# A change to a kernel

A Trainium2 kernel in raw Bass. Each change is traced through the code before it is run; then its result is given, and at the end why.

## The inputs

From the reference program:

~~~python
kernel_name = 'mk_cond_seq_d2_seqx_r8_2ebdb4'
~~~

The reference program's inputs, by name, type and shape:

~~~text
x: float32 [8, 128, 144]
cond_1152: float32 [8, 144]
L0_cond_W_qkv: float32 [144, 432]
L0_cond_b_qkv: float32 [432]
L0_cond_W_proj: float32 [144, 144]
L0_cond_b_proj: float32 [144]
L0_cond_W_fc1: float32 [144, 576]
L0_cond_b_fc1: float32 [576]
L0_cond_W_fc2: float32 [576, 144]
L0_cond_b_fc2: float32 [144]
L0_cond_W_ada: float32 [144, 864]
L0_cond_b_ada: float32 [864]
L1_cond_qkv_w: float32 [144, 432]
L1_cond_qkv_b: float32 [432]
L1_cond_out_w: float32 [144, 144]
L1_cond_out_b: float32 [144]
L1_cond_w1: float32 [144, 576]
L1_cond_b1: float32 [576]
L1_cond_w2: float32 [576, 144]
L1_cond_b2: float32 [144]
L1_cond_ada_w: float32 [144, 864]
L1_cond_ada_b: float32 [864]
~~~

## The kernel

This version passes the check below. Parts that the changes do not touch are left out, as marked.

~~~python
import concourse.bass as bass
from concourse import mybir
from contextlib import ExitStack
def dit_two_blocks(nc, x, cond_t, w_ada, w_qkv, w_proj, w_fc1, w_fc2, marks, out):
    F32 = mybir.dt.float32
    F32R = mybir.dt.float32r
    ALU = mybir.AluOpType
    ACT = mybir.ActivationFunctionType
    AX = mybir.AxisListType
    B, T, C = x.shape
    L = w_qkv.shape[0]
    P = 128
    H = 16
    D = C // H
    R = C - P
    F = w_fc1.shape[2]
    MT = -(-F // P)
    FR = F - (MT - 1) * P
    HP = P // 4
# ... lines 20 to 22 left out
    BANK = 512
# ... lines 24 to 27 left out
    ADA = 6 * C
    AC = ADA // 4
    LO_R, HI_R, ONES, LO_A = C, C + R, C + 2 * R, 2 * P
    MAX_HI, MAX_LO = 3 * D, 3 * D + 1
    ctx = ExitStack()
    with ctx:
        def sb(name, shape, dt=F32):
            return ctx.enter_context(nc.sbuf_tensor(name, shape, dt))
        def sem(name):
            return ctx.enter_context(nc.semaphore(name))
        X = sb("X", [P, B, C])
        MOD1 = sb("MOD1", [P, B, 3 * C])
        MOD2 = sb("MOD2", [P, B, 3 * C])
        consts = sb("consts", [P, P + 1])
        ident, low_row = consts[:, 0:P], consts[:, P:P + 1]
        ident_r = sb("ident_r", [P, P], F32R)
        cT = sb("cT", [P, 2, B])
        ce = sb("ce", [P, 2, B])
        cr = sb("cr", [P, 2, B])
        cs = sb("cs", [P, 2, HP])
        wada = sb("wada", [P, L, 2, ADA])
        ada = sb("ada", [P, L, AC])
        raw_q = sb("raw_q", [P, 2, 3 * C])
        wq = sb("wq", [P, 3, 3 * C], F32R)
        raw_1 = sb("raw_1", [P, 2, MT * P])
        w1 = sb("w1", [P, 3, MT * P], F32R)
        split_hi = sb("split_hi", [P, MT * P], F32R)
        split_lo = sb("split_lo", [P, MT * P])
        w2 = sb("w2", [P, MT, C])
        wp = sb("wp", [P, 2, C])
        bst = sb("bst", [P, 2, 6])
        mv = sb("mv", [P, 2, 2])
        veps = sb("veps", [P, 2])
# ... lines 61 to 66 stand in the diff
        h1m = sb("h1m", [P, 2, C])
        hf = sb("hf", [P, 2, C])
        HS = sb("HS", [P, 2, 3 * P], F32R)
        HT = sb("HT", [P, 3, T], F32R)
        HTM = sb("HTM", [P, NG, 3, GB * T], F32R)
        QK = sb("QK", [P, 3, 2, H * HP], F32R)
        V = sb("V", [P, 4, H * HP])
# ... lines 74 to 79 left out
        warm = sb("warm", [P, BANK], F32R)
# ... lines 81 to 85 left out
        GE = sb("GE", [P, NG, MT, GB * T])
        S1 = ctx.enter_context(nc.psum_tensor("S1", [P, 2 * BANK], F32))
        S2 = ctx.enter_context(nc.psum_tensor("S2", [P, 2 * BANK], F32))
# ... lines 89 to 96 stand in the diff
        wada_rest_in = [sem(f"wada{i}_rest_in") for i in range(L)]
        raw_q_in = sem("raw_q_in")
# ... lines 99 to 106 stand in the diff
        ada_out = [sem(f"ada{i}_out") for i in range(L)]
        dve_step = sem("dve_step")
        pool_step = sem("pool_step")
        cleared = sem("cleared")
        warm_ready = sem("warm_ready")
        wp_cleared = sem("wp_cleared")
        pool_cleared = sem("pool_cleared")
        dve_cleared = sem("dve_cleared")
# ... lines 115 to 118 left out
        ada_ready = sem("ada_ready")
        masked = sem("masked")
        wq_hi = sem("wq_hi")
        wq_ready = sem("wq_ready")
        w1_hi = sem("w1_hi")
        w1_ready = sem("w1_ready")
        stats_done = sem("stats_done")
        scaled = sem("scaled")
        rstd_done = sem("rstd_done")
        h_ready = sem("h_ready")
        hs_hi = sem("hs_hi")
        hs_lo = sem("hs_lo")
        t1_done = sem("t1_done")
        ht_evac = sem("ht_evac")
        qkv_done = sem("qkv_done")
# ... lines 134 to 160 left out
        def fc2_bank(l, b):
            return b7 if l == L - 1 and b % 2 else b4
        def s1_bank(b, half):
            return S2 if b == 0 and half == 1 else S1
        def heads(ap):
            return ap.rearrange("p (h r) -> p h r", r=HP)
        def by_row(ap):
            return ap.rearrange("p (g j r) -> p j g r", r=HP, g=G)
        FIRST, LAST = -3, B + 1
        def norms(i):
            if i < B - 4:
                return [i + 3]
# ... lines 173 to 178 stand in the diff
        @block.sync
        def _(sp):
            def load(to, frm, s):
                sp.dma_start(to, frm).then_inc(s, 16)
            def load_split(raw, w, l, n, s):
                load(raw[:, 0, 0:n], w[l, 0:P, :], s)
                load(raw[0:w.shape[1] - P, 1, 0:n], w[l, P:, :], s)
            def load_ada(l, half):
                cols = slice(half * 3 * C, (half + 1) * 3 * C)
                load(wada[:, l, 0, cols], w_ada[l, 0:P, cols], wada_in[2 * l + half])
            def store_ada(l):
                sp.wait_ge(ada_ready, l + 1)
                load(ada_dram[l, :, :].rearrange("b (g c) -> g b c", g=4), ada[:, l, :], ada_out[l])
            def load_mods(mod, l, b0, b1, half, s):
                load(mod[:, b0:b1, :],
                     ada_dram[l, b0:b1, half * 3 * C:(half + 1) * 3 * C].partition_broadcast(P), s)
# ... lines 195 to 200 stand in the diff
                    sp.wait_ge(proj_done, B * l)
                else:
                    sp.wait_ge(wp_cleared, 1)
                load(wp[:, 0, :], w_proj[l, 0:P, :], wp_in)
                load(wp[0:R + 1, 1, :], w_proj[l, P:C + 1, :], wp_in)
            def load_fc1(l):
                if l > 0:
                    sp.wait_ge(w1_ready, l)
                load_split(raw_1, w_fc1, l, F, raw_1_in)
            def load_fc2(l):
                if l > 0:
                    sp.wait_ge(fc2_done, B * l)
                load(w2[:, 0:MT - 1, :], w_fc2[l, 0:(MT - 1) * P, :].rearrange("(m p) c -> p m c", p=P), w2_in)
                load(w2[0:FR + 1, MT - 1, :], w_fc2[l, (MT - 1) * P:F + 1, :], w2_in)
            def load_mod1(l):
                sp.wait_ge(ada_out[l], 16)
# ... lines 217 to 224 stand in the diff
            def load_mod2(l, pair):
                if l > 0 and pair == 0:
# ... lines 227 to 245 stand in the diff
            load_fc1(0)
            load_proj(0)
            for l in range(L):
                for b in range(B):
                    sp.wait_ge(kt_evac, B * l + b + 1)
# ... lines 251 to 261 left out
            for b in range(B):
                sp.wait_ge(x2_done, B * (L - 1) + b + 1)
                load(out[b, :, :], X[:, b, :], out_done)
            sp.wait_ge(out_done, 16 * B)
        @block.gpsimd
        def _(pool):
            steps, masks = [0], [0]
            def link(ins):
                steps[0] += 1
                ins.then_inc(pool_step, 1)
                pool.wait_ge(pool_step, steps[0])
            def low_weights(l, part, raw, w, n, hi, ready):
                pieces = [slice(c, min(c + P, n)) for c in range(0, n, P)]
                if part == 0:
                    pool.wait_ge(hi, 2 * l + 1)
                    for c in pieces:
                        last = nc.gpsimd.tensor_scalar(split_lo[:, c], split_hi[:, c].bitcast(F32), low_row, 1.0,
                                                       ALU.mult, ALU.mult)
                    last.then_inc(masked, 1)
                elif part == 1:
                    masks[0] += 1
                    pool.wait_ge(masked, masks[0])
                    for c in pieces:
                        nc.gpsimd.tensor_tensor(w[:, 2, c], raw[:, 1, c], split_lo[:, c], ALU.subtract)
                else:
                    pool.wait_ge(hi, 2 * l + 2)
# ... lines 288 to 293 stand in the diff
                nc.gpsimd.tensor_tensor(rstd[:, q % 2:q % 2 + 1], veps[:, q % 2:q % 2 + 1], mhalf[:],
                                        ALU.pow).then_inc(rstd_done, 1)
            def modulate(q, l, b):
                k = slice(q % 2, q % 2 + 1)
# ... lines 298 to 307 stand in the diff
                hs, h = HS[:, q % 2, :], hf[:, q % 2, :]
                pool.wait_ge(hs_hi, q + 1)
                nc.gpsimd.tensor_tensor(hs[:, LO_A:LO_A + P], h[:, 0:P], hs[:, 0:P].bitcast(F32), ALU.subtract)
                nc.gpsimd.tensor_tensor(hs[:, LO_R:LO_R + R], h[:, P:C], hs[:, P:C].bitcast(F32), ALU.subtract)
                nc.gpsimd.tensor_copy(hs[:, HI_R:HI_R + R], hs[:, P:C].bitcast(F32)).then_inc(hs_lo, 1)
            def add_residual(n, b):
                pool.wait_ge(mul_done, n + 1)
                nc.gpsimd.tensor_tensor(X[:, b, :], X[:, b, :], tmp[:, n % 2, :], ALU.add).then_inc(x1_done, 1)
            def slot(l, i):
                q0, n = 2 * B * l, B * l + i
                for q in norms(i):
                    inv_std(q0 + q)
                for q in norms(i):
                    if q < B:
                        modulate(q0 + q, l, q)
                if 2 <= i < 5:
                    low_weights(l, i - 2, raw_1, w1, MT * P, w1_hi, w1_ready)
                if 6 <= i < 9 and l + 1 < L:
                    low_weights(l + 1, i - 6, raw_q, wq, 3 * C, wq_hi, wq_ready)
                for q in norms(i):
# ... lines 328 to 344 stand in the diff
                    for i in range(FIRST, 0):
                        slot(l + 1, i)
# ... lines 347 to 354 stand in the diff
            def high_part(q):
                act.wait_ge(h_ready, q + 1)
                if q >= 2:
                    act.wait_ge(t1_done, q - 1)
                nc.scalar.copy(HS[:, q % 2, 0:C], hf[:, q % 2, :]).then_inc(hs_hi, 1)
            def evac_ht(q, n):
                act.wait_ge(t1_done, q + 1)
                if n > 0:
                    act.wait_ge(qkv_done, n)
                nc.scalar.copy(HT[:].rearrange("p k t -> p (k t)"), b5[:, 0:3 * T]).then_inc(ht_evac, 1)
            def split_qkv(n):
                act.wait_ge(qkv_done, n + 1)
                if n >= 3:
                    act.wait_ge(t3_done, n - 2)
                if n >= 4:
                    act.wait_ge(pv_done[1], n - 3)
                for k, slot in ((0, 0), (1, D)):
                    src = b5[:, k * C:(k + 1) * C].rearrange("p (h d) -> p h d", d=D)
                    dst = heads(QK[:, n % 3, k, :])[:, :, slot:slot + 2 * D].rearrange("p h (s d) -> p h s d", d=D)
                    nc.scalar.copy(dst, src.unsqueeze(2).broadcast_to([P, H, 2, D]))
                nc.scalar.copy(heads(V[:, n % 4, :])[:, :, 0:D],
                               b5[:, 2 * C:3 * C].rearrange("p (h d) -> p h d", d=D)).then_inc(split_done, 1)
            def evac_q1(n):
                act.wait_ge(tq_done, n + 1)
                if n >= 2:
                    act.wait_ge(s1_done[1], n - 1)
                nc.scalar.copy(Q1T[:, n % 2, :], b7[:]).then_inc(q1_evac, 1)
            def evac_q2(n):
# ... lines 383 to 385 left out
                nc.scalar.copy(Q2T[:], b6[:]).then_inc(q2_evac, 1)
# ... lines 387 to 392 left out
            def evac_ot(n):
# ... lines 394 to 396 left out
                nc.scalar.copy(OT[:], b7[:, 0:2 * T]).then_inc(ot_evac, 1)
            def evac_o(n):
# ... lines 399 to 401 left out
                nc.scalar.copy(oT[:].rearrange("p k t -> p (k t)"), b4[:, 0:2 * T]).then_inc(o_evac, 1)
            def evac_htm(q, n):
# ... lines 404 to 407 left out
                nc.scalar.copy(HTM[:, g, :, c:c + T],
                               b5[:, 0:3 * T].rearrange("p (k t) -> p k t", k=3)).then_inc(ht_evac, 1)
            def gelu(gg, g, m):
# ... lines 411 to 413 left out
                rows = P if m < MT - 1 else FR
                nc.scalar.activation(GE[0:rows, g, m, :], fc1_bank[(MT * g + m) % 4][0:rows, :],
                                     ACT.Gelu_apprx_tanh).then_inc(gelu_done, 1)
            def finish_ada(l):
                act.wait_ge(ada_mm, l + 1)
                nc.scalar.copy(ada[:, l, :], ada_bank[l][:, 0:AC]).then_inc(ada_ready, 1)
            def slot(l, i):
                q0, n0 = 2 * B * l, B * l
                for q in transposes(i)[0:1]:
                    if q < B:
                        evac_ht(q0 + q, n0 + q)
                    else:
# ... lines 426 to 434 stand in the diff
                    high_weights(i - 1, l, raw_1, w1, MT * P, raw_1_in, w1_hi)
                if i in (6, 7) and l + 1 < L:
                    if i == 6:
                        act.wait_ge(qkv_done, n0 + B)
                    high_weights(i - 6, l + 1, raw_q, wq, 3 * C, raw_q_in, wq_hi)
                if 0 <= i - 1 < B:
                    exp_half(n0 + i - 1, 0)
                if 0 <= i + 2 < B:
                    split_qkv(n0 + i + 2)
                if l + 1 < L and i == B - 1:
                    finish_ada(l + 1)
                if 0 <= i - 2 < B:
# ... lines 447 to 453 stand in the diff
                if 0 <= i < B:
                    evac_q2(n0 + i)
                if 0 <= i - 1 < B:
                    evac_ot(n0 + i - 1)
                for q in split_norms(i)[1]:
                    high_part(q0 + q)
                for q in transposes(i)[1:]:
                    evac_htm(q0 + q, n0 + q - B)
# ... lines 462 to 480 stand in the diff
                q0, n0 = 2 * B * l + B, B * l
                gelu(NG * l, 0, 3)
                high_part(q0 + B - 1)
# ... lines 484 to 486 left out
                for m in range(MT):
                    gelu(NG * l + 1, 1, m)
                    if l + 1 < L and m - 3 in range(FIRST, 0):
                        slot(l + 1, m - 3)
        @block.vector
        def _(dve):
            steps = [0]
            def link(ins):
                steps[0] += 1
                ins.then_inc(dve_step, 1)
                dve.wait_ge(dve_step, steps[0])
            def norm_stats(q, b):
                if q >= 2:
                    dve.wait_ge(h_ready, q - 1)
                link(nc.vector.bn_stats(bst[:, q % 2, :], X[:, b, :]))
                nc.vector.bn_aggr(mv[:, q % 2, :], bst[:, q % 2, :]).then_inc(stats_done, 1)
            def scale_mlp(q, l, b):
                dve.wait_ge(stats_done, q + 1)
                dve.wait_ge(mod2_in[b // 2], 16 * (l + 1))
                nc.vector.scalar_tensor_tensor(out=h1m[:, q % 2, :], in0=X[:, b, :], scalar=mv[:, q % 2, 0:1],
                                               in1=MOD2[:, b, C:2 * C],
                                               op0=ALU.subtract, op1=ALU.mult).then_inc(scaled, 1)
            def shift_mlp(q, l, b):
                dve.wait_ge(scaled, B * l + b + 1)
                dve.wait_ge(rstd_done, q + 1)
                dve.wait_ge(h_ready, q)
                dve.wait_ge(hs_lo, q - 1)
# ... lines 514 to 528 stand in the diff
                dve.wait_ge(hs_hi, q + 1)
                dve.wait_ge(hs_lo, q)
                nc.vector.tensor_tensor(hs[:, LO_A:LO_A + P], h[:, 0:P], hs[:, 0:P].bitcast(F32), ALU.subtract)
                nc.vector.tensor_tensor(hs[:, LO_R:LO_R + R], h[:, P:C], hs[:, P:C].bitcast(F32), ALU.subtract)
                nc.vector.tensor_copy(hs[:, HI_R:HI_R + R], hs[:, P:C].bitcast(F32)).then_inc(hs_lo, 1)
# ... lines 534 to 544 stand in the diff
                    v = heads(QK[:, n % 3, k, :])
                    last = nc.vector.tensor_tensor(v[:, :, slot:slot + D],
                                                   b5[:, k * C:(k + 1) * C].rearrange("p (h d) -> p h d", d=D),
                                                   v[:, :, D:2 * D].bitcast(F32), ALU.subtract)
                last.then_inc(lo_done, 1)
            def evac_kt(n):
                dve.wait_ge(tk_done, n + 1)
                if n >= 3:
                    dve.wait_ge(s2_done[1], n - 2)
                nc.vector.tensor_copy(KT[:, n % 3, :], b6[:]).then_inc(kt_evac, 1)
            def neg_max(b, n, half):
                dve.wait_ge(s1_done[half], n + 1)
                if n >= 2:
                    dve.wait_ge(nm_done, n - 1)
                nc.vector.tensor_reduce(nm[:, n % 2, half * H // 2:(half + 1) * H // 2],
                                        s1_bank(b, half)[:].rearrange("p (h t) -> p h t", t=T), AX.X, ALU.max,
                                        negate=True).then_inc(max_done[half], 1)
            def split_max(n):
                v = by_row(QK[:, n % 3, 0, :])
                m = nm[:, n % 2, :].rearrange("p (j g) -> p j g", g=G).unsqueeze(3)
                dve.wait_ge(max_done[1], n + 1)
                link(nc.vector.tensor_copy(v[:, :, :, MAX_HI:MAX_HI + 1], m))
                nc.vector.tensor_tensor(v[:, :, :, MAX_LO:MAX_LO + 1], m, v[:, :, :, MAX_HI:MAX_HI + 1].bitcast(F32),
                                        ALU.subtract).then_inc(nm_done, 1)
            def normalise(n):
                v = b4[:, 0:2 * T].rearrange("p (a r) -> p a r", r=HP)[:, :, 0:2 * ODD].rearrange(
# ... lines 571 to 573 left out
                link(nc.vector.reciprocal(r, v[:, :, :, D:D + 1]))
                if n > 0:
                    dve.wait_ge(t5_done, n)
                nc.vector.tensor_tensor(o[:, 0:C].rearrange("p (a k d) -> p a k d", d=D, k=2), v[:, :, :, 0:D],
                                        r.broadcast_to([P, H // 2, 2, D]), ALU.mult).then_inc(norm_done, 1)
            def gate(n, b):
# ... lines 580 to 582 left out
                nc.vector.tensor_tensor(tmp[:, n % 2, :], b4[:, 2 * T:2 * T + C], MOD1[:, b, 2 * C:3 * C],
                                        ALU.mult).then_inc(mul_done, 1)
            def residual2(l, b):
                n = B * l + b
                dve.wait_ge(fc2_done, n + 1)
                nc.vector.tensor_tensor(tmp2[:, n % 2, :], fc2_bank(l, b)[:, 0:C], MOD2[:, b, 2 * C:3 * C],
                                        ALU.mult).then_inc(mul2_done, 1)
                dve.wait_ge(mul2_done, n + 1)
                nc.vector.tensor_tensor(X[:, b, :], X[:, b, :], tmp2[:, n % 2, :], ALU.add).then_inc(x2_done, 1)
            def stats(l, q):
                n = B * l
# ... lines 594 to 600 stand in the diff
            def slot(l, i):
# ... lines 602 to 616 stand in the diff
                    if q >= B:
                        scale_mlp(q0 + q, l, q - B)
                        shift_mlp(q0 + q, l, q - B)
                if l > 0 and i == 0:
                    residual2(l - 1, GB)
                if 0 <= i + 2 < B:
                    low_qk(n + 2)
                if 0 <= i and i + 1 < B:
                    neg_max(i + 1, n + 1, 0)
                if l > 0 and i in (0, 1):
                    residual2(l - 1, GB + 2 * i + 1)
                for q in split_norms(i)[1]:
                    scale_mlp(q0 + q, l, q - B)
                    shift_mlp(q0 + q, l, q - B)
                if 0 <= i - 2 < B:
# ... lines 632 to 645 stand in the diff
            link(nc.vector.reciprocal(cr[:], ce[:]))
# ... lines 647 to 666 stand in the diff
                low_part(2 * B * (l + 1) - 1)
                if l + 1 < L:
                    residual2(l, 0)
                    stats(l + 1, 0)
                    for i in range(FIRST, 0):
                        slot(l + 1, i)
# ... lines 673 to 676 left out
        def _(pe):
            def keep_warm(bank, times):
                for _ in range(times):
                    nc.tensor.matmul(bank[:], warm[:, 0:P], warm[:], start=True, stop=True)
            def transpose_h(q):
                pe.wait_ge(hs_lo, q + 1)
                for k in range(3):
                    last = nc.tensor.transpose(b5[:, k * T:(k + 1) * T].bitcast(F32R),
                                               HS[:, q % 2, k * P:(k + 1) * P], ident_r[:])
                last.then_inc(t1_done, 1)
# ... lines 687 to 692 stand in the diff
                pairs = ((0, 0), (0, 1), (1, 2), (2, 0))
                for k, (h, w) in enumerate(pairs):
                    last = nc.tensor.matmul(b5[:, 0:3 * C], HT[:, h, :], wq[:, w, :], start=(k == 0), stop=(k == 3))
                last.then_inc(qkv_done, 1)
            def transpose_k(l, b, n):
                pe.wait_ge(lo_done, n + 1)
                if b >= 2:
# ... lines 700 to 707 stand in the diff
                last.then_inc(tk_done, 1)
            def transpose_q(b, n):
                if b >= 3:
# ... lines 711 to 716 stand in the diff
                last.then_inc(tq_done, 1)
            def rows_of(half, k, rows=HP):
                return slice(HP * (2 * half + k), HP * (2 * half + k) + rows)
# ... lines 720 to 733 left out
            def first_scores(n):
                if n == 0:
                    pe.wait_ge(ada_ready, 1)
                else:
                    pe.wait_ge(gelu_done, MT * NG * (n // B))
                    pe.wait_ge(max_done[1], n)
                pe.wait_ge(kt_evac, n + 1)
                pe.wait_ge(q1_evac, n + 1)
                for g in range(G):
                    for half in range(2):
                        max_scores(0, n, half, g)
# ... lines 745 to 768 left out
            def transpose_q2(b, n):
                pe.wait_ge(kt_evac, n + 2 if b + 1 < B else n + 1)
                keep_warm(b6, 2)
# ... lines 772 to 776 left out
            def values(b, n, half):
# ... lines 778 to 783 left out
                for k in range(2):
                    for g in range(G):
                        j = 2 * half + k
                        h, p = G * g + j, G * j + g
                        last = nc.tensor.matmul(b7[HP * g:HP * (g + 1), half * T:(half + 1) * T],
                                                V[:, n % 4, HP * h - ODD * k:HP * (h + 1) - ODD * k],
                                                Pr[:, p * T:(p + 1) * T], start=(k == 0), stop=(k == 1))
                last.then_inc(pv_done[half], 1)
            def transpose_ot(l, b, n):
# ... lines 793 to 795 left out
                elif l > 0:
                    pe.wait_ge(mul2_done, n)
                for half in range(2):
                    by_half = b4[:, 0:2 * T].rearrange("p (g a r) -> p a g r", a=2, r=HP)
                    last = nc.tensor.transpose(by_half[:, half, :, :], OT[:, half * T:(half + 1) * T], ident)
                last.then_inc(t4_done, 1)
            def transpose_o(n):
                pe.wait_ge(norm_done, n + 1)
                for k in range(2):
                    last = nc.tensor.transpose(b4[:, k * T:(k + 1) * T], o[:, k * P:(k + 1) * P], ident)
                last.then_inc(t5_done, 1)
            def project(l, b, n):
# ... lines 808 to 810 left out
                for k in range(2):
                    last = nc.tensor.matmul(b4[:, 2 * T:2 * T + C], oT[:, k, :], wp[:, k, :],
                                            start=(k == 0), stop=(k == 1))
                last.then_inc(proj_done, 1)
            def fc1(l, g, m):
# ... lines 816 to 821 left out
                elif k == 0:
                    pe.wait_ge(max_done[1], B * (l + 1))
                elif k == 2:
                    pe.wait_ge(exp_done[1], B * (l + 1))
                pairs = ((0, 0), (0, 2), (1, 0), (2, 1))
                for s, (w, h) in enumerate(pairs):
                    last = nc.tensor.matmul(fc1_bank[k % 4], w1[:, w, m * P:(m + 1) * P], HTM[:, g, h, :],
                                            start=(s == 0), stop=(s == 3))
                last.then_inc(fc1_done, 1)
            def fc2(l, b, n):
# ... lines 832 to 835 left out
                elif l < L - 1:
                    pe.wait_ge(mul2_done, n)
                elif b >= 2:
                    pe.wait_ge(mul2_done, n - 1)
                c = (b % GB) * T
                for m in range(MT):
                    if b % GB == 0:
                        pe.wait_ge(gelu_done, MT * (NG * l + g) + m + 1)
                    rows = P if m < MT - 1 else FR + 1
# ... lines 845 to 850 stand in the diff
                pe.wait_ge(wada_rest_in[l], 16)
                for k, rows in enumerate((P, R + 2)):
                    for g in range(4):
                        last = nc.tensor.matmul(ada_bank[l][HP * g:HP * (g + 1), 0:AC], cs[0:rows, k, :],
                                                wada[0:rows, l, k, AC * g:AC * (g + 1)],
                                                start=(k == 0), stop=(k == 1))
                last.then_inc(ada_mm, 1)
            def slot(l, i):
# ... lines 859 to 861 left out
                for q in transposes(i)[0:1]:
                    if 1 <= q <= B:
                        pe.wait_ge(lo_done, n - i + q)
                    elif q > 0 or l > 0:
                        pe.wait_ge(ht_evac, q0 + q)
                    if l + 1 < L and i == B:
                        pe.wait_ge(ada_ready, l + 2)
                    transpose_h(q0 + q)
                if 0 <= i + 1 < B:
# ... lines 871 to 886 stand in the diff
                if l > 0 and i == 0:
                    fc2(l - 1, GB, n - B + GB)
                if i == B:
                    pair_x(i, n)
                if i == LAST:
# ... lines 892 to 898 left out
                if i > 0 and 0 <= i + 2 < B:
                    qkv(l, i + 2, q0 + i + 2, n + 2)
# ... lines 901 to 918 left out
                    transpose_h(q0 + q)
                if 0 <= i - 1 < B:
# ... lines 921 to 938 stand in the diff
                q0, n0 = 2 * B * l, B * l
                pe.wait_ge(ht_evac, q0 + 2 * B - 2)
# ... lines 941 to 949 left out
                if l + 1 < L:
                    slot(l + 1, -2)
                    fc2(l, 3, n0 + 3)
                    slot(l + 1, -1)
# ... lines 954 to 960 left out
def kernel(**inputs):
# ... lines 962 to 965 left out
    def by_layer(names, rows):
        return np.stack([np.concatenate(rows(np.asarray(inputs[w]), np.asarray(inputs[b])[None, :])) for w, b in names])
# ... lines 968 to 979 left out
    marks = np.zeros((128, 129), np.float32)
    marks[:, 0:128] = np.eye(128, dtype=np.float32)
    marks[2 * rest:3 * rest, 128] = 1.0
    marks[3 * rest + 1, 128] = 1.0
    arrays = {
        "x": x,
        "cond_t": np.ascontiguousarray(np.asarray(inputs["cond_1152"]).T),
# ... lines 987 to 991 left out
        "marks": marks,
# ... lines 993 to 1000 left out
~~~

## The check

Each version is built for the chip and then run in the instruction-level simulator with its race detector on. The run must end, and the outputs must be finite and agree with the reference within bounds. A version can fail by a data race, a semaphore race, a deadlock, NaN or inf, wrong values, a read of memory that it has not written, or a refusal by the build. The simulator fills memory that was never written with NaN and refuses most reads of bytes that still belong to an earlier tile. The race detector takes semaphore waits and drains, with what follows from them, as order. Queue order serves between TensorE's matmuls and transposes, except in the row-tile case below; on another engine it does not order a compute instruction's write after an earlier compute instruction's read, whatever the distance. It also counts as data races, when nothing orders them, two engines on one PSUM bank and 32-partition quadrant, reads included; two matmuls from different row tiles of one tiling mode into one bank and quadrant; and two Pool instructions in which different Q7 cores both read or both write the same 16 partitions, the cores being counted from each operand's start partition. A wait on an engine's compute instruction covers its earlier compute instructions. Most reads of SBUF or PSUM bytes last written under another tensor's name are refused, padding included.

## Change 1, to the kernel above

~~~diff
--- before.py
+++ after.py
@@ -61,6 +61,7 @@
         rstd = sb("rstd", [P, 2])
         shift0 = sb("shift0", [P, 2])
         mhalf = sb("mhalf", [P, 1])
+        neg_low = sb("neg_low", [P, 1])
         table = sb("table", [P, 1])
         h1 = sb("h1", [P, C])
         h2 = sb("h2", [P, C])
@@ -89,8 +90,9 @@
         b4, b5, b6, b7 = (ctx.enter_context(nc.psum_tensor(f"bank{i}", [P, BANK], F32)) for i in (4, 5, 6, 7))
         fc1_bank = [S1[:, 0:BANK], S1[:, BANK:], S2[:, 0:BANK], S2[:, BANK:]]
         ada_bank = [fc1_bank[0], b5]
+        first_mods_bank = [b6, b7, b4]
         ada_dram = nc.dram_tensor("ada_scratch", (L, HP, ADA), F32, kind="Internal").ap()
-        x_in = [sem("x_first_in"), sem("x_rest_in")]
+        x_in = [sem("x_first_in"), sem("x_second_in"), sem("x_rest_in")]
         const_in = sem("const_in")
         cond_in = sem("cond_in")
         wada_in = [sem(f"wada{i}_in") for i in range(2 * L)]
@@ -99,8 +101,8 @@
         raw_1_in = sem("raw_1_in")
         w2_in = sem("w2_in")
         wp_in = sem("wp_in")
-        mod1_first = sem("mod1_first")
-        mod1_first_mm = sem("mod1_first_mm")
+        mods_mm = sem("mods_mm")
+        wq_rest_ready = sem("wq_rest_ready")
         mod1_in = [sem(f"mod1_{b}_in") for b in (0, 2, 4)]
         mod2_in = [sem(f"mod2_{i}_in") for i in range(B // 2)]
         out_done = sem("out_done")
@@ -173,6 +175,7 @@
             return {B - 4: [B - 1, B], B: [i + 4, i + 5], B + 1: [i + 5]}.get(i, [i + 4])
         def split_norms(i):
             return (norms(i), []) if i == B else (norms(i)[0:1], norms(i)[1:])
+        FIRST_NORMS = 3
         def transposes(i):
             return norms(i - 1) if i > FIRST else []
         block = ctx.enter_context(nc.Block())
@@ -195,6 +198,7 @@
             def load_qkv(l):
                 if l > 0:
                     sp.wait_ge(wq_ready, l)
+                    sp.wait_ge(wq_rest_ready, 1)
                 load_split(raw_q, w_qkv, l, 3 * C, raw_q_in)
             def load_proj(l):
                 if l > 0:
@@ -217,8 +221,6 @@
                 if l > 0:
                     sp.wait_ge(mul_done, B * (l - 1) + GB)
                 for k, (b0, b1) in enumerate(((0, 2), (2, 4), (4, B))):
-                    if l == 0 and k == 0:
-                        continue
                     if l > 0 and b1 == B:
                         sp.wait_ge(mul_done, B * l)
                     load_mods(MOD1, l, b0, b1, 0, mod1_in[k])
@@ -227,19 +229,15 @@
                     sp.wait_ge(mul2_done, B * l)
                 load_mods(MOD2, l, 2 * pair, 2 * pair + 2, 1, mod2_in[pair])
             load_ada(0, 0)
-            sp.wait_ge(cleared, 1)
-            load(cT[:, 0, :], cond_t[0:P, :], cond_in)
-            load(cT[0:R, 1, :], cond_t[P:C, :], cond_in)
             load(wada[0:R + 2, 0, 1, :], w_ada[0, P:, :], wada_rest_in[0])
-            load_ada(0, 1)
-            load(X[:, 0, :], x[0, :, :], x_in[0])
             sp.wait_ge(cleared, 2)
             load_qkv(0)
-            load(consts[:], marks, const_in)
+            load_ada(0, 1)
+            for k, (b0, b1) in enumerate(((1, FIRST_NORMS), (FIRST_NORMS, B))):
+                load(X[:, b0:b1, :], x[b0:b1, :, :].rearrange("b t c -> t b c"), x_in[k + 1])
             load(wada[0:R + 2, 1, 1, :], w_ada[1, P:, :], wada_rest_in[1])
             for half in range(2):
                 load_ada(1, half)
-            load(X[:, 1:B, :], x[1:B, :, :].rearrange("b t c -> t b c"), x_in[1])
             store_ada(0)
             load_mod1(0)
             sp.wait_ge(cleared, 3)
@@ -288,6 +286,13 @@
                     for c in pieces:
                         last = nc.gpsimd.tensor_tensor(w[:, 1, c], raw[:, 0, c], w[:, 0, c].bitcast(F32), ALU.subtract)
                     last.then_inc(ready, 1)
+            def low_weights_first():
+                n = 3 * C
+                pool.wait_ge(wq_hi, 1)
+                for c in range(0, n, C):
+                    last = nc.gpsimd.tensor_tensor(wq[:, 1, c:c + C], raw_q[:, 0, c:c + C], wq[:, 0, c:c + C].bitcast(F32),
+                                                   ALU.subtract)
+                last.then_inc(wq_ready, 1)
             def inv_std(q):
                 pool.wait_ge(stats_done, q + 1)
                 link(nc.gpsimd.tensor_scalar(veps[:, q % 2:q % 2 + 1], mv[:, q % 2, 1:2], 1.0, EPS, ALU.mult, ALU.add))
@@ -298,10 +303,7 @@
                 pool.wait_ge(rstd_done, q + 1)
                 link(nc.gpsimd.tensor_scalar(shift0[:, k], mv[:, q % 2, 0:1], rstd[:, k], -1.0, ALU.mult, ALU.mult))
                 link(nc.gpsimd.tensor_scalar(h1[:], X[:, b, :], rstd[:, k], shift0[:, k], ALU.mult, ALU.add))
-                if l == 0 and b < 2:
-                    pool.wait_ge(mod1_first, b + 1)
-                else:
-                    pool.wait_ge(mod1_in[min(b // 2, 2)], 16 * l if b < 2 else 16 * (l + 1))
+                pool.wait_ge(mod1_in[min(b // 2, 2)], 16 * (l + 1))
                 link(nc.gpsimd.tensor_tensor(h2[:], h1[:], MOD1[:, b, C:2 * C], ALU.mult))
                 nc.gpsimd.tensor_tensor(hf[:, q % 2, :], h2[:], MOD1[:, b, 0:C], ALU.add).then_inc(h_ready, 1)
             def low_part(q):
@@ -328,17 +330,18 @@
                     low_part(q0 + q)
                 if 0 <= i - 2 < B:
                     add_residual(n - 2, i - 2)
-            nc.gpsimd.memset(warm[:].bitcast(F32), 0.0).then_inc(warm_ready, 1)
             nc.gpsimd.memset(mhalf[:], -0.5)
             link(nc.gpsimd.memset(V[:], 0.0))
             nc.gpsimd.memset(V[:].rearrange("p a (h r) -> p (a h) r", r=HP)[:, :, D:D + 1], 1.0)
             nc.gpsimd.memset(GE[:, :, MT - 1, :], 1.0).then_inc(pool_cleared, 1)
             inv_std(0)
-            low_part(0)
-            slot(0, FIRST + 1)
+            low_weights_first()
+            for q in range(1, FIRST_NORMS):
+                inv_std(q)
+                low_part(q)
             pool.wait_ge(const_in, 16)
             for l in range(L):
-                for i in range(-1 if l == 0 else 0, LAST + 1):
+                for i in range(LAST + 1):
                     slot(l, i)
                 inv_std(2 * B * (l + 1) - 1)
                 if l + 1 < L:
@@ -347,8 +350,8 @@
         @block.scalar
         def _(act):
             def high_weights(part, l, raw, w, n, arrived, hi):
+                act.wait_ge(arrived, 32 * (l + 1))
                 if part == 0:
-                    act.wait_ge(arrived, 32 * (l + 1))
                     nc.scalar.copy(split_hi[:, 0:n], raw[:, 1, 0:n]).then_inc(hi, 1)
                 else:
                     nc.scalar.copy(w[:, 0, 0:n], raw[:, 0, 0:n]).then_inc(hi, 1)
@@ -426,9 +429,6 @@
                         evac_htm(q0 + q, n0 + q - B)
                 if i == LAST:
                     nc.scalar.activation(table[:], mhalf[:], ACT.Gelu_apprx_tanh)
-                if l == 0 and i == -2:
-                    act.wait_ge(mod1_first_mm, 2)
-                    nc.scalar.copy(MOD1[:, 1, :], b7[:, 0:3 * C]).then_inc(mod1_first, 1)
                 if 0 <= i + 1 < B:
                     evac_q1(n0 + i + 1)
                 if i in (1, 2):
@@ -447,7 +447,7 @@
                     evac_o(n0 + i - 2)
                 for q in split_norms(i)[0]:
                     high_part(q0 + q)
-                if i == 0:
+                if l > 0 and i == 0:
                     nc.scalar.activation(table[:], mhalf[:], ACT.Exp)
                 if 0 <= i - 1 < B:
                     exp_half(n0 + i - 1, 1)
@@ -462,19 +462,26 @@
                 if i == LAST:
                     for m in range(3):
                         gelu(NG * l, 0, m)
+            nc.scalar.dma_start(cT[:, 0, :], cond_t[0:P, :]).then_inc(cond_in, 16)
+            act.wait_ge(cleared, 1)
+            nc.scalar.dma_start(cT[0:R, 1, :], cond_t[P:C, :]).then_inc(cond_in, 16)
+            nc.scalar.dma_start(X[:, 0, :], x[0, :, :]).then_inc(x_in[0], 16)
+            nc.scalar.dma_start(consts[:], marks).then_inc(const_in, 16)
             act.wait_ge(cond_in, 32)
             nc.scalar.activation(ce[:], cT[:], ACT.Exp, scale=-1.0).then_inc(silu_e, 1)
-            for part in range(2):
+            for part in (1, 0):
                 high_weights(part, 0, raw_q, wq, 3 * C, raw_q_in, wq_hi)
-            act.wait_ge(mod1_first_mm, 1)
-            nc.scalar.copy(MOD1[:, 0, :], b6[:, 0:3 * C]).then_inc(mod1_first, 1)
             act.wait_ge(dve_cleared, 1)
-            slot(0, FIRST)
+            high_part(0)
             finish_ada(0)
-            act.wait_ge(dve_cleared, 2)
+            evac_ht(0, 0)
+            high_part(1)
             act.wait_ge(pool_cleared, 1)
-            for i in (-2, -1):
-                slot(0, i)
+            split_qkv(0)
+            evac_q1(0)
+            evac_ht(1, 1)
+            high_part(2)
+            split_qkv(1)
             for l in range(L):
                 for i in range(LAST + 1):
                     slot(l, i)
@@ -514,15 +521,18 @@
                 nc.vector.scalar_tensor_tensor(out=hf[:, q % 2, :], in0=h1m[:, q % 2, :], scalar=rstd[:, q % 2:q % 2 + 1],
                                                in1=MOD2[:, b, 0:C],
                                                op0=ALU.mult, op1=ALU.add).then_inc(h_ready, 1)
-            def modulate_first():
-                dve.wait_ge(stats_done, 1)
-                dve.wait_ge(mod1_first, 1)
-                link(nc.vector.scalar_tensor_tensor(out=h1m[:, 0, :], in0=X[:, 0, :], scalar=mv[:, 0, 0:1],
-                                                    in1=MOD1[:, 0, C:2 * C],
+            def modulate_first(q):
+                k, bank = q % 2, first_mods_bank[q]
+                dve.wait_ge(stats_done, q + 1)
+                dve.wait_ge(mods_mm, q + 1)
+                link(nc.vector.scalar_tensor_tensor(out=h1m[:, k, :], in0=X[:, q, :], scalar=mv[:, k, 0:1],
+                                                    in1=bank[:, C:2 * C],
                                                     op0=ALU.subtract, op1=ALU.mult))
-                dve.wait_ge(rstd_done, 1)
-                nc.vector.scalar_tensor_tensor(out=hf[:, 0, :], in0=h1m[:, 0, :], scalar=rstd[:, 0:1],
-                                               in1=MOD1[:, 0, 0:C],
+                dve.wait_ge(rstd_done, q + 1)
+                if q >= 2:
+                    dve.wait_ge(hs_lo, q - 1)
+                nc.vector.scalar_tensor_tensor(out=hf[:, k, :], in0=h1m[:, k, :], scalar=rstd[:, k:k + 1],
+                                               in1=bank[:, 0:C],
                                                op0=ALU.mult, op1=ALU.add).then_inc(h_ready, 1)
             def low_part(q):
                 hs, h = HS[:, q % 2, :], hf[:, q % 2, :]
@@ -534,11 +544,8 @@
             def low_weights_first():
                 n = 3 * C
                 dve.wait_ge(wq_hi, 2)
-                link(nc.vector.tensor_scalar(split_lo[:, 0:n], split_hi[:, 0:n].bitcast(F32), low_row, 1.0,
-                                             ALU.mult, ALU.mult))
-                nc.vector.tensor_tensor(wq[:, 2, :], raw_q[:, 1, :], split_lo[:, 0:n], ALU.subtract)
-                nc.vector.tensor_tensor(wq[:, 1, :], raw_q[:, 0, :], wq[:, 0, :].bitcast(F32),
-                                        ALU.subtract).then_inc(wq_ready, 1)
+                nc.vector.scalar_tensor_tensor(out=wq[:, 2, :], in0=split_hi[:, 0:n].bitcast(F32), scalar=neg_low[:],
+                                               in1=raw_q[:, 1, :], op0=ALU.mult, op1=ALU.add).then_inc(wq_rest_ready, 1)
             def low_qk(n):
                 dve.wait_ge(split_done, n + 1)
                 for k, slot in ((0, 2 * D), (1, 0)):
@@ -594,7 +601,7 @@
                 if q >= B:
                     dve.wait_ge(x1_done, n + q - B + 1)
                 elif l == 0:
-                    dve.wait_ge(x_in[min(q, 1)], 16)
+                    dve.wait_ge(x_in[0 if q == 0 else 1 if q < FIRST_NORMS else 2], 16)
                 else:
                     dve.wait_ge(x2_done, n - B + q + 1)
                 norm_stats(2 * B * l + q, q % B)
@@ -602,15 +609,15 @@
                 q0, n = 2 * B * l, B * l + i
                 if l > 0 and i < 0:
                     residual2(l - 1, i + 4)
-                if 0 <= i + 1 < B:
+                if 0 <= i + 1 < B and (l > 0 or i > 0):
                     evac_kt(n + 1)
-                if i == 0:
+                if l > 0 and i == 0:
                     neg_max(i, n, 0)
                 if l > 0 and i == 1:
                     residual2(l - 1, GB + 2)
                 if 0 <= i - 2 < B:
                     normalise(n - 2)
-                if 0 <= i < B:
+                if 0 <= i < B and (l > 0 or i > 0):
                     neg_max(i, n, 1)
                     split_max(n)
                 for q in split_norms(i)[0]:
@@ -632,14 +639,19 @@
                     gate(n - 2, i - 2)
                 for q in norms(i + 1) if i < LAST else [2 * B - 1]:
                     stats(l, q)
-            nc.vector.memset(cT[:], 0.0).then_inc(cleared, 1)
+            nc.vector.memset(cT[:, 1, :], 0.0).then_inc(cleared, 1)
             nc.vector.memset(raw_q[:, 1, :], 0.0).then_inc(cleared, 1)
+            nc.vector.memset(warm[:].bitcast(F32), 0.0).then_inc(warm_ready, 1)
             nc.vector.memset(cs[:, 0, :], 0.0)
             nc.vector.memset(cs[:, 1, :], 1.0)
             nc.vector.memset(raw_1[:], 0.0).then_inc(cleared, 1)
             nc.vector.memset(wp[:, 1, :], 0.0).then_inc(wp_cleared, 1)
-            link(nc.vector.memset(HS[:].bitcast(F32), 0.0))
-            nc.vector.memset(HS[:, :, ONES:ONES + 2].bitcast(F32), 1.0).then_inc(dve_cleared, 1)
+            nc.vector.memset(HS[:, :, ONES + 2:LO_A].bitcast(F32), 0.0)
+            nc.vector.memset(HS[:, :, ONES:ONES + 2].bitcast(F32), 1.0)
+            for third in range(3):
+                for k, fill in ((0, 0.0), (1, 1.0)):
+                    last = nc.vector.memset(heads(QK[:, third, k, :])[:, :, MAX_HI:HP].bitcast(F32), fill)
+            last.then_inc(dve_cleared, 1)
             dve.wait_ge(cond_in, 32)
             dve.wait_ge(silu_e, 1)
             link(nc.vector.tensor_scalar_add(ce[:], ce[:], 1.0))
@@ -647,20 +659,29 @@
             for r, k in ((P, 0), (R, 1)):
                 last = nc.vector.tensor_tensor(cs[0:r, k, 0:B], cT[0:r, k, :], cr[0:r, k, :], ALU.mult)
             last.then_inc(silu_done, 1)
-            nc.vector.memset(QK[:, :, 0, :].bitcast(F32), 0.0)
             stats(0, 0)
-            link(nc.vector.memset(QK[:, :, 1, :].bitcast(F32), 0.0))
-            for third in range(3):
-                last = nc.vector.memset(heads(QK[:, third, 1, :])[:, :, MAX_HI:MAX_LO + 1].bitcast(F32), 1.0)
-            last.then_inc(dve_cleared, 1)
-            modulate_first()
             dve.wait_ge(const_in, 16)
             nc.vector.tensor_copy(ident_r[:], ident).then_inc(ident_ready, 1)
+            link(nc.vector.tensor_scalar(neg_low[:], low_row, -1.0, None, ALU.mult))
+            modulate_first(0)
+            low_part(0)
+            stats(0, 1)
             low_weights_first()
+            modulate_first(1)
+            stats(0, 2)
+            low_qk(0)
+            modulate_first(2)
+            evac_kt(0)
             link(nc.vector.memset(o[:], 0.0))
             nc.vector.memset(o[:, C:C + 1], 1.0)
+            stats(0, 3)
+            neg_max(0, 0, 0)
+            low_qk(1)
+            neg_max(0, 0, 1)
+            split_max(0)
+            evac_kt(1)
             for l in range(L):
-                for i in range(FIRST if l == 0 else 0, LAST + 1):
+                for i in range(LAST + 1):
                     slot(l, i)
                 scale_mlp(2 * B * (l + 1) - 1, l, B - 1)
                 shift_mlp(2 * B * (l + 1) - 1, l, B - 1)
@@ -687,6 +708,7 @@
             def qkv(l, b, q, n):
                 if b == 0:
                     pe.wait_ge(wq_ready, l + 1)
+                    pe.wait_ge(wq_rest_ready, 1)
                 pe.wait_ge(ht_evac, q + 1)
                 if b > 2:
                     keep_warm(b5, 1)
@@ -700,8 +722,6 @@
                     pe.wait_ge(q2_evac, n - 1)
                 if b == 1:
                     pe.wait_ge(kt_evac, n)
-                if b == 0 and l == 0:
-                    pe.wait_ge(mod1_first, 1)
                 for g in range(G):
                     last = nc.tensor.transpose(b6[:, g * T:(g + 1) * T].bitcast(F32R),
                                                QK[:, n % 3, 1, g * P:(g + 1) * P], ident_r[:])
@@ -711,6 +731,8 @@
                     pe.wait_ge(ot_evac, n - 2)
                 elif b > 0:
                     pe.wait_ge(q1_evac, n)
+                elif n == 0:
+                    pe.wait_ge(h_ready, 2)
                 for g in range(G):
                     last = nc.tensor.transpose(b7[:, g * T:(g + 1) * T].bitcast(F32R),
                                                QK[:, n % 3, 0, g * P:(g + 1) * P], ident_r[:])
@@ -845,6 +867,14 @@
                     last = nc.tensor.matmul(fc2_bank(l, b)[:, 0:C], GE[0:rows, g, m, c:c + T], w2[0:rows, m, :],
                                             start=(m == 0), stop=(m == MT - 1))
                 last.then_inc(fc2_done, 1)
+            def first_mods(b):
+                if b == 0:
+                    pe.wait_ge(wada_in[0], 16)
+                    pe.wait_ge(wada_rest_in[0], 16)
+                for k, rows in enumerate((P, R + 2)):
+                    last = nc.tensor.matmul(first_mods_bank[b][:, 0:2 * C], cs[0:rows, k, b:b + 1].broadcast_to([rows, P]),
+                                            wada[0:rows, 0, k, 0:2 * C], start=(k == 0), stop=(k == 1))
+                last.then_inc(mods_mm, 1)
             def ada_columns(l):
                 for half in range(2):
                     pe.wait_ge(wada_in[2 * l + half], 16)
@@ -871,16 +901,9 @@
                     transpose_q(i + 1, n + 1)
                 if l > 0 and i in (-2, -1):
                     fc1(l - 1, 1, i + 4)
-                if l == 0 and i == -2:
-                    pe.wait_ge(ada_ready, 1)
-                    for g in range(2):
-                        row = HP * g + 1
-                        last = nc.tensor.matmul(b7[:, AC * g:AC * (g + 1)], ident[:, row:row + 1].broadcast_to([P, P]),
-                                                ada[:, 0, :], start=True, stop=True)
-                    last.then_inc(mod1_first_mm, 1)
                 if l > 0 and i == 1:
                     fc2(l - 1, GB + 2, n - 1 - B + GB + 2)
-                if i == 0:
+                if l > 0 and i == 0:
                     first_scores(n)
                 if i <= 0 and 0 <= i + 2 < B:
                     qkv(l, i + 2, q0 + i + 2, n + 2)
@@ -921,18 +944,25 @@
                     for half in range(2):
                         values(i - 1, n - 1, half)
             pe.wait_ge(warm_ready, 1)
-            keep_warm(b4, 10)
+            spare = fc1_bank[3]
+            keep_warm(spare, 7)
             pe.wait_ge(silu_done, 1)
-            pe.wait_ge(wada_in[0], 16)
-            pe.wait_ge(wada_rest_in[0], 16)
-            for k, rows in enumerate((P, R + 2)):
-                last = nc.tensor.matmul(b6[:, 0:3 * C], cs[0:rows, k, 0:1].broadcast_to([rows, P]),
-                                        wada[0:rows, 0, k, 0:3 * C], start=(k == 0), stop=(k == 1))
-            last.then_inc(mod1_first_mm, 1)
+            first_mods(0)
+            first_mods(1)
             ada_columns(0)
             pe.wait_ge(ident_ready, 1)
-            slot(0, -2)
-            slot(0, -1)
+            transpose_h(0)
+            keep_warm(spare, 2)
+            qkv(0, 0, 0, 0)
+            first_mods(2)
+            keep_warm(spare, 2)
+            transpose_k(0, 0, 0)
+            transpose_q(0, 0)
+            transpose_h(1)
+            first_scores(0)
+            keep_warm(b5, 1)
+            qkv(0, 1, 1, 1)
+            keep_warm(b4, 2)
             for l in range(L):
                 for i in range(LAST + 1):
                     slot(l, i)
~~~

### Trace

1. Hunks in order.
 - `neg_low` [P,1] is added.
 - `first_mods_bank = [b6, b7, b4]` is added, `x_in` becomes three semaphores, and `mods_mm` and `wq_rest_ready` replace `mod1_first` and `mod1_first_mm`.
 - `FIRST_NORMS = 3` is added.
 - `load_qkv` gains a wait on `wq_rest_ready`.
 - `load_mod1` now loads pair 0 at l=0 too.
 - The first loads are reordered; cT, X[:,0] and consts move to the scalar queue.
 - Pool gets `low_weights_first`, a simpler wait in `modulate`, and a new prologue. The `warm` memset moves to the vector engine.
 - Scalar loses the MOD1 copies, takes parts as (1, 0), and gets an unrolled prologue.
 - Vector gets `modulate_first(q)` reading PSUM, a fused `low_weights_first`, smaller HS and QK memsets, and an unrolled prologue.
 - TensorE gets `first_mods`, a new wait in `transpose_q`, and an unrolled prologue with `keep_warm` on spare, b5 and b4.

2. Shapes. `MAX_LO = 3 * D + 1` must lie below HP=32, and H=16. With D=9, C=144 and R=16, so 3C=432 fits a bank, and T=128. The HS columns are then 0:144 high, 144:160 LO_R, 160:176 HI_R, 176:178 ones, 178:256 pad, 256:384 LO_A. Does the smaller HS memset leave a hole? It covers `ONES + 2:LO_A` and `ONES:ONES + 2`; `high_part` and `low_part` write the rest before `hs_lo`. No hole.

3. QK. `split_qkv` writes 0:18 (k=0) and 9:27 (k=1); `low_qk` writes 18:27 and 0:9. The memset fills 27:32 with 0.0 or 1.0. K's columns 29:32 are now 1 instead of 0, but Q's are 0 there, so products stay 0. Scalar waits `dve_cleared` 1, which sits on the last of these memsets, before any copy.

4. cT. `memset(cT[:, 1, :])` increments `cleared`, and the scalar queue waits for it before loading rows 0:R of half 1. Half 0 is fully loaded by its own DMA. The reader waits `cond_in` 32. Ordered. raw_q: SP waits `cleared` 2 before `load_qkv(0)`. Ordered.

5. wq at l=0. Scalar runs part 1 first: `wq[:,0]`, `wq_hi` 1; then part 0: `split_hi`, `wq_hi` 2. Pool's `pool.wait_ge(wq_hi, 1)` suits its reading of `wq[:, 0]`, and the vector engine's wait at 2 suits `split_hi`. The fused form gives raw − low·hi, with `neg_low` linked before use. Its operands are all SBUF. The `qkv` waits on `wq_ready` 1 and `wq_rest_ready` 1 close both. The reload of raw_q at l=1 waits for both too. Scalar's later rewrite of `split_hi` follows `qkv_done`, which follows `wq_rest_ready`.

6. PSUM use by `modulate_first`. Each instruction has one PSUM tensor input, and X, `h1m` and the scalars are in SBUF, so the one-PSUM-input rule is kept. b6 is read for q=0, and `transpose_k(0,0,0)` waits `lo_done` 1, which comes later on the vector engine. b7 is read for q=1, and `transpose_q` waits `h_ready` 2. b4 is read for q=2; `keep_warm(b4, 2)` comes after `first_scores(0)`, which waits `kt_evac` 1, and `evac_kt(0)` follows `modulate_first(2)`. Those three close.

7. b5 in the TensorE prologue. `transpose_h(0)` writes b5; `evac_ht(0, 0)` reads it; `qkv(0, 0, 0, 0)` waits `ht_evac` 1 and writes b5. `split_qkv(0)` and `low_qk(0)` read it, and `transpose_k` waits `lo_done` 1 before `transpose_h(1)` writes b5 again. `t1_done` becomes 2. Next comes `first_scores(0)`, then `keep_warm(b5, 1)`, then `qkv(0, 1, 1, 1)`, whose `pe.wait_ge(ht_evac, q + 1)` asks for 2.
 Question: is `evac_ht(1, 1)`, which copies `b5[:, 0:3 * T]` to HT, finished when `keep_warm(b5, 1)` overwrites the bank? Between them TensorE waits, in `first_scores(0)`, on `ada_ready` 1, `kt_evac` 1 and `q1_evac` 1.

8. What those waits imply. Scalar's order is `split_qkv(0)`, `evac_q1(0)`, `evac_ht(1, 1)`, `high_part(2)`. `q1_evac` 1 is raised by the instruction before `evac_ht(1, 1)`, so it does not cover it. `kt_evac` 1 comes from the vector engine after `modulate_first(2)`, which needs `mods_mm` 3, `rstd_done` 3 and `hs_lo` 1; `rstd_done` 3 needs Pool's `low_part(1)`, thus `hs_hi` 2, which scalar raised before `split_qkv(0)`. None needs `ht_evac` 2. `ada_ready` 1 is older still. The body of `max_scores` is left out; no printed line there names `ht_evac`.
 In contrast, `keep_warm(b5, 1)` inside `qkv` stands after the `ht_evac` wait. The new call stands before it.

9. Consequence. The keep-warm matmul covers all 128 partitions and 512 columns of b5 with start=True and a zero `warm`. It writes the bank that scalar reads in `evac_ht(1, 1)`, with no order between them. The Trainium skill's PSUM page makes two engines on one bank and quadrant at once an error, and requires a semaphore guard. If the matmul wins, HT would hold zeros for batch 1; but the race comes first.

10. MOD1 for pair 0. The gate reads `MOD1[:, b, 2 * C:3 * C]` for b=0 and 1 at l=0, now filled by the DMA on `mod1_in[0]`. Who waits for it? Pool's `modulate` at l=0 now starts at b=3 and waits `mod1_in[1]` and `mod1_in[2]` only; it first reads `mod1_in[0]` at l=1. The gate's three lines before the operation are left out, but they are unchanged, and in the earlier version `mod1_in[0]` got no increment at l=0, so a wait there for 16 in the first slots would have hung the passing kernel. The Trainium skill's DMA page says completion is not FIFO per issuing engine, so the wait on a later load does not cover this one. A second unordered write and read.

11. Deadlock. TensorE `first_mods(2)` needs only `qkv(0)` before it; vector `modulate_first(2)` needs `mods_mm` 3; `kt_evac` 1 then frees `first_scores(0)`; `qkv(0,1)` needs `ht_evac` 2, which scalar reaches with `t1_done` 2 and `qkv_done` 1. `split_qkv(1)` and `low_qk(1)` follow. No cycle shows.

12. X. `stats` waits `x_in` 0, 1 and 2 for b=0, b=1 and 2, and b≥3, which matches the three loads. `consts` is read after `const_in` 16.

13. Weighing. The overwrite of b5 is unordered on every schedule and is met in the prologue; the MOD1 gate column is a second unordered pair, met later. Both are data races, and the first one may also spoil values. Startup otherwise seems ordered. The forecast is a data race on bank b5.

Verdict before the run: it fails with a data race (chance of passing: 6 in 100).

### Result

The version failed with a data race.

~~~text
PsumBankConflict: PSUM bank conflict (core 0): PE WRITE(bank5) and the earlier Activation READ(bank5) both use PSUM bank 5, partitions 0-31, and nothing orders them: the earlier instruction is Activation instruction #16 and engine PE is only synchronized with Activation instructions through #15.
Prior Instruction I-627 : ACT TensorCopy wait:S[qkv_done]>=1 out=[dt.float32r@HT_set:[[384, 128], [1, 384]]] in=[dt.float32@bank5_set:[[512, 128], [1, 384]]]  update:S[ht_evac]++1
Current Instruction I-2103 :  PE Matmult out=[dt.float32@bank5_set:[[512, 128], [1, 512]]] in=[dt.float32r@warm_set:[[512, 128], [1, 512]], dt.float32r@warm_set:[[512, 128], [1, 128]]] start_tensor_calc=True stop_tensor_calc=True tile_size=(128, 128) tile_position=(0, 0) 
~~~

## Trying a fix

Steps 7 to 9 found this: PE I-2103 is the prologue's `keep_warm(b5, 1)`, Activation #16 (I-627) is `evac_ht(1, 1)`, and PE's waits reach only #15, `evac_q1(0)`. The repair waits for `ht_evac` 2 first. Step 10's missing `mod1_in[0]` wait, likely a second race, goes into `gate`.

~~~diff
--- before.py
+++ after.py
@@ -585,4 +585,6 @@
                                         r.broadcast_to([P, H // 2, 2, D]), ALU.mult).then_inc(norm_done, 1)
             def gate(n, b):
+                if n == 0:
+                    dve.wait_ge(mod1_in[0], 16)
                 dve.wait_ge(proj_done, n + 1)
                 if n >= 2:
@@ -961,4 +963,5 @@
             transpose_h(1)
             first_scores(0)
+            pe.wait_ge(ht_evac, 2)
             keep_warm(b5, 1)
             qkv(0, 1, 1, 1)
~~~

`ht_evac` 2 covers the scalar read of b5, and `evac_ht(1, 1)` needs only `t1_done` 2 and `qkv_done` 1, both issued earlier, so no cycle arises. The `gate` wait covers both batches of pair 0; layer 1's reload waits for `mul_done`, so its increment follows this wait. Left-out waits in the slots and the other unrolled prologue counts remain the risk, but the printed ones agree, which favours a pass. Chance of passing: 77 in 100.

The patched version passed the check.

The passing run confirms the patch. The `ht_evac` wait cures the fault and gives up the overlap of the warm matmul with `evac_ht(1, 1)`. The `gate` hunk rested on left-out lines. Both hunks ran together, so the run does not show whether the check needs it; a chip has that order already, as the hindsight shows. The patched version was not run on a chip.

## Why change 1 failed

The rule, stated by the check, is that two engines on one PSUM bank and quadrant need an order, reads included. Before the change the only printed filler on b5 stands inside `qkv`, after `pe.wait_ge(ht_evac, q + 1)`; the new `keep_warm(b5, 1)` stands before that wait.

A chip could be harmed too, if the timing lets the write meet the read: the PSUM page gives a collision error with wrong read data, and the zero `warm` product may overwrite HT's source (not run).

The trace in hindsight. The forecast was right; steps 7 and 8 decided it.

Step 10 is false in "the wait on a later load does not cover this one". Completion is not FIFO per issuing engine in general, but here both loads fill 128 partitions from SP on the same 16 engines, and by the Trainium skill's DMA page each semaphore write lands after earlier writes of its engine. `modulate` for b=3 waits for `mod1_in[1]`, and `low_qk(3)`, before the first gate in slot 2, waits for `split_done` 4, which follows from `h_ready` 4. So for a chip step 13's "second unordered pair" is false as well, and so is the second race that the try called likely.

Step 2's D=9 follows from the printed `D = C // H`, with C=144 and H=16. Steps 8 and 10 rested partly on left-out lines.

To carry over. When a filler matmul is placed ahead of a call that holds the bank's wait, check that an earlier TensorE wait already covers the bank's last reader; a semaphore raised one instruction before that read does not.
